# A change to a kernel

A Trainium2 kernel in raw Bass. Each change is traced through the code before it is run; then its result is given, and at the end why.

## The inputs

The reference program's inputs, by name, type and shape:

~~~text
x: float32 [8, 112, 256]
ctx_768: float32 [8, 375, 192]
L0_attn_W_in: float32 [256, 1160]
L0_attn_W_out: float32 [512, 256]
L0_attn_dt_bias: float32 [8]
L0_attn_A_log: float32 [8]
L0_attn_D_skip: float32 [8]
L0_attn_norm_weight: float32 [512]
L0_xattn_Wq: float32 [256, 1024]
L0_xattn_Wk: float32 [192, 1024]
L0_xattn_Wv: float32 [192, 1024]
L0_xattn_Wo: float32 [1024, 256]
L0_xattn_bo: float32 [256]
L0_ffn_Wg: float32 [256, 8]
L0_ffn_W1: float32 [8, 256, 512]
L0_ffn_W2: float32 [8, 512, 256]
L1_attn_wq: float32 [256, 64]
L1_attn_bq: float32 [64]
L1_attn_wqc: float32 [64, 128]
L1_attn_bqc: float32 [128]
L1_attn_wqr: float32 [256, 128]
L1_attn_bqr: float32 [128]
L1_attn_wkv: float32 [256, 64]
L1_attn_bkv: float32 [64]
L1_attn_wkr: float32 [256, 128]
L1_attn_bkr: float32 [128]
L1_attn_wkc: float32 [64, 128]
L1_attn_bkc: float32 [128]
L1_attn_wv: float32 [64, 256]
L1_attn_bv: float32 [256]
L1_attn_wo: float32 [256, 256]
L1_attn_bo: float32 [256]
L1_xattn_Wq: float32 [256, 1024]
L1_xattn_Wk: float32 [192, 1024]
L1_xattn_Wv: float32 [192, 1024]
L1_xattn_Wo: float32 [1024, 256]
L1_xattn_bo: float32 [256]
L1_ffn_base_w: float32 [256, 256]
L1_ffn_base_b: float32 [256]
L1_ffn_lora_A: float32 [256, 8]
L1_ffn_lora_B: float32 [8, 8, 256]
L1_ffn_router_w: float32 [8, 256]
L1_ffn_router_b: float32 [8]
~~~

## The kernel

This version passes the check below. Parts that the changes do not touch are left out, as marked.

~~~python
from contextlib import ExitStack
import numpy as np
import concourse.bass as bass
from concourse import mybir
F32 = mybir.dt.float32
F32R = mybir.dt.float32r
BF16 = mybir.dt.bfloat16
ALU = mybir.AluOpType
ACT = mybir.ActivationFunctionType
AX_X = mybir.AxisListType.X
EXP_LN = "natural_log_exp_and_others"
B, T, D = 8, 112, 256
N = B * T
S, DC = 375, 192
KD = D // 128
ST, SP_ = 3, S // 3
SE = S + 1
CB = DC - 128
EPS = 1e-5
# ... lines 20 to 24 left out
INNER = 1024
# ... lines 26 to 30 left out
C_ID = 0
# ... lines 32 to 56 left out
    inv = 1.0 / np.float32(10000.0) ** (np.arange(PAIRS, dtype=np.float32) / np.float32(PAIRS))
# ... lines 58 to 63 left out
def accumulate(pe, out, pairs):
    last = None
    for k, (lhs, rhs) in enumerate(pairs):
        last = pe.matmul(out, lhs, rhs, start=(k == 0), stop=(k == len(pairs) - 1))
    return last
# ... lines 69 to 73 left out
def wait_past(eng, sem, value):
    if not isinstance(value, int) or value > 0:
        eng.wait_ge(sem, value)
class Chain:
    def __init__(self, eng, sem, links):
        self.eng, self.sem, self.links, self.item, self.done = eng, sem, links, 0, links
    def start(self, item):
        assert self.done == self.links, f"{self.sem.name}: {self.done} links"
        self.item, self.done = item, 0
    def resume(self, item, done):
        self.item, self.done = item, done
    def link(self, ins):
        self.done += 1
        ins.then_inc(self.sem, 1)
        self.eng.wait_ge(self.sem, self.item * self.links + self.done)
# ... lines 89 to 108 left out
class Core:
    def __init__(self, nc, ctx):
        self.nc = nc
        self.phase_sems = []
        sb = lambda name, shape: ctx.enter_context(nc.sbuf_tensor(name, shape, F32))
        self.x = sb("x", [T, B, D])
        self.xt = sb("xt", [128, KD, N])
        self.const = sb("const", [128, C_END])
        self.rows = sb("rows", [T, R_END])
        self.bank = [ctx.enter_context(nc.psum_tensor(f"bank{k}", [128, 512], F32)) for k in range(8)]
        self.loaded = ctx.enter_context(nc.semaphore("const_loaded"))
        self.wq, self.wk, self.wv = sb("wq", [128, KD, INNER]), sb("wk", [128, 2, INNER]), sb("wv", [128, 2, INNER])
        self.wo, self.bo = sb("wo", [128, INNER // 128, D]), sb("bo", [T, D])
        self.xw_loaded = ctx.enter_context(nc.semaphore("cross_weights_loaded"))
# ... lines 123 to 128 left out
    def sem(self, name):
        self.phase_sems.append(self.nc.alloc_semaphore(name=name))
        return self.phase_sems[-1]
# ... lines 132 to 156 left out
    def load_lora_weights(self, sp, d):
        w = self.lora_w
        for at, end, n in ((0, D, "base_wt"), (D, D + E1, "router_wt"), (D + E1, W_LORA, "lora_a")):
            sp.dma_start(w[:, :, at:end], d[n].rearrange("(c p) n -> p c n", p=128)).then_inc(self.lora_loaded, 16)
        sp.dma_start(self.lora_bias[:, :], d["ffn_bias"]).then_inc(self.lora_loaded, 16)
        sp.dma_start(self.lora_b[:, :], d["lora_b"]).then_inc(self.lora_loaded, 16)
    def c(self, rows, start, width):
        return self.const[0:rows, start:start + width]
def project_time_and_gate(core, d, zs, dt, dta, cosine, sine):
    nc = core.nc
    bank = core.bank
    with ExitStack() as ctx:
        sb = lambda name, shape: ctx.enter_context(nc.sbuf_tensor(name, shape, F32))
# ... lines 170 to 181 left out
        angles_ready, act_chain, dve_chain = core.sem("angles_ready"), core.sem("p1_act"), core.sem("p1_dve")
# ... lines 183 to 265 left out
    bank = core.bank
    with ExitStack() as ctx:
        sb = lambda name, shape: ctx.enter_context(nc.sbuf_tensor(name, shape, F32))
        pair = lambda name, shape: [sb(f"{name}{p}", shape) for p in range(2)]
# ... lines 270 to 282 left out
        res, normed = sb("res", [T, D]), sb("normed", [T, D])
        stats, mv, rstd, pad = sb("stats", [T, 6]), sb("mv", [T, 2]), sb("rstd", [T, 1]), sb("pad", [T, 1])
        sem = lambda name: core.sem("ss_" + name)
# ... lines 286 to 289 left out
        turned, turned_copied = sem("turned"), sem("turned_copied")
        scores_ready, mix_ready, y_ready, y2_ready = sem("scores_ready"), sem("mix_ready"), sem("y_ready"), sem("y2_ready")
        yt_ready, yt_copied, rms_ready, out_ready = sem("yt_ready"), sem("yt_copied"), sem("rms_ready"), sem("out_ready")
        var_ready, rstd_ready, normed_ready, nt_ready, nt_copied = (
            sem("var_ready"), sem("rstd_ready"), sem("normed_ready"), sem("nt_ready"), sem("nt_copied"))
        front_chain, middle_chain, end_chain, act_chain = sem("dve_front"), sem("dve_middle"), sem("dve_end"), sem("act")
        with nc.Block() as block:
            @block.sync
            def _(sp):
                def load(i, p):
                    wait_past(sp, xs_ready, i - 1)
                    sp.dma_start(xt_in[p][:, :, :], d["xt_items"][i].rearrange("(c p) n -> p c n", p=128)).then_inc(x_loaded[p], 16)
                core.load_cross_weights(sp, d, 0)
                with sp.Fori(1, B // 2) as k:
                    load(2 * k, 0)
                    load(2 * k + 1, 1)
# ... lines 306 to 333 left out
                def scores(i):
                    pe.wait_ge(turned_copied, 2 * i + 2)
                    wait_past(pe, yt_copied, i)
                    for h in range(H0):
                        half = slice(h % 2 * NS, (h % 2 + 1) * NS)
                        last = pe.matmul(bank[7 * (1 - h % 2)][0:T, h // 2 * T:(h // 2 + 1) * T], rot_t[half, 0, h // 2, :],
                                         rot_t[half, 1, h // 2, :], start=True, stop=True)
                    last.then_inc(scores_ready, 1)
                def weigh(i, p):
                    pe.wait_ge(mix_ready, i + 1)
                    pe.wait_ge(xdt_ready, i + 1)
                    for h in range(H0):
                        last = pe.matmul(bank[5][0:T, h * P0:(h + 1) * P0], mix[:, h, :], xs_dt[p][:, h * P0:(h + 1) * P0],
                                         start=True, stop=True)
                    last.then_inc(y_ready, 1)
# ... lines 349 to 412 left out
                def copy_turned(i):
                    dve.wait_ge(turned, i + 1)
                    wait_past(dve, scores_ready, i)
                    dve.tensor_copy(rot_t[:, 1, :, :], bank[6][:, 0:4 * T].rearrange("n (m t) -> n m t", m=4)).then_inc(turned_copied, 1)
# ... lines 417 to 441 left out
                def normalize(i):
                    dve.wait_ge(rstd_ready, i + 1)
                    chain_e.link(dve.tensor_scalar(normed[:, :], res[:, :], mv[:, 0:1], rstd[:, :], ALU.subtract, ALU.mult))
                    dve.sem_inc(normed_ready, 1)
                    chain_e.link(dve.tensor_copy(core.x[:, i, :], normed[:, :]))
# ... lines 447 to 468 left out
                def copy_turned(i):
                    act.wait_ge(turned, i + 1)
                    wait_past(act, scores_ready, i)
                    act.copy(rot_t[:, 0, :, :], bank[5][:, 0:4 * T].rearrange("n (m t) -> n m t", m=4)).then_inc(turned_copied, 1)
# ... lines 473 to 502 left out
                def deviation(i):
                    act.wait_ge(var_ready, i + 1)
                    chain.link(act.activation(rstd[:, :], mv[:, 1:2], ACT.Ln))
                    chain.link(act.activation(rstd[:, :], rstd[:, :], ACT.Exp, scale=-0.5))
                    act.sem_inc(rstd_ready, 1)
# ... lines 508 to 539 left out
def cross_attention(core, d, layer):
    nc = core.nc
    G, DH = ((16, 64), (8, 128))[layer]
    PER = 128 // DH
    U = G // PER
    SCALE = DH ** -0.5
    M = INNER // 128
    HU = U // 2
    bank = core.bank
    RA, RB, OUT, NT = "ra", "rb", "out", "nt"
# ... lines 550 to 574 left out
        return next(n for b, n, kind, a in jobs(u, heads, front, tail) if kind == what)
# ... lines 576 to 580 left out
    with ExitStack() as ctx:
        sb = lambda name, shape: ctx.enter_context(nc.sbuf_tensor(f"x{layer}_{name}", shape, F32))
        sbr = lambda name, shape: ctx.enter_context(nc.sbuf_tensor(f"x{layer}_{name}", shape, F32R))
        pair = lambda name, shape: [sb(f"{name}{p}", shape) for p in range(2)]
        pair_r = lambda name, shape: [sbr(f"{name}{p}", shape) for p in range(2)]
        ctx_t = pair("ctx_t", [128, 2, SE])
        rest_high = sbr("rest_high", [128, SE])
        ctx_high, ctx_low, ctx_rest = pair_r("ctx_high", [128, SE]), pair_r("ctx_low", [128, SE]), pair_r("ctx_rest", [128, SE])
        w_high, w_low, w_rest, w_rest_low = (
            {n: sbr(f"w{n}_{part}", [128, INNER]) for n in "kv"} for part in ("high", "low", "rest", "rest_low"))
        kt, v, qt = pair("kt", [128, M, S]), pair("v", [SP_, ST, INNER]), pair("qt", [128, M, T])
        prob = pair("prob", [T, S])
        prob_t = [[sb(f"prob_t{p}{e}", [SP_, ST, T]) for e in range(PER)] for p in range(2)]
        negmax, total, inv = sb("negmax", [T, G]), sb("total", [T, G]), sb("inv", [T, INNER])
        inv_head = sb("inv_head", [T, G])
        r_sb, ot = pair("r_sb", [128, HU, T]), sb("ot", [128, M, T])
        res, normed = sb("res", [T, D]), sb("normed", [T, D])
        stats, mv, rstd, pad = sb("stats", [T, 6]), sb("mv", [T, 2]), sb("rstd", [T, 1]), sb("pad", [T, 1])
        sem = lambda name: core.sem(f"x{layer}_{name}")
        ctx_loaded = [sem("ctx_loaded0"), sem("ctx_loaded1")]
        job_ready, job_used = [sem("job_ready0"), sem("job_ready1")], [sem("job_used0"), sem("job_used1")]
        s_ready, max_ready, p_ready, pt_ready, pt_copied, pv_done = (
            sem("s_ready"), sem("max_ready"), sem("p_ready"), sem("pt_ready"), sem("pt_copied"), sem("pv_done"))
        inv_head_ready, inv_ready, ot_ready = sem("inv_head_ready"), sem("inv_ready"), sem("ot_ready")
        var_ready, rstd_ready, normed_ready = sem("var_ready"), sem("rstd_ready"), sem("normed_ready")
        dve_chain, act_chain = sem("dve"), sem("act")
        split_chain, split_done, w_rounded, w_split = sem("split_chain"), sem("split_done"), sem("w_rounded"), sem("w_split")
        bias_added = sem("bias_added")
        S_BANK = lambda u, e: bank[2 + (e if PER == 2 else u % 2)]
        T_BANK = lambda u, e: bank[4 + (e if PER == 2 else u % 2)]
# ... lines 611 to 623 left out
        with nc.Block() as block:
            @block.sync
            def _(sp):
                for i in range(B):
                    if i >= 2:
                        sp.wait_ge(split_done, i - 1)
                    sp.dma_start(ctx_t[i % 2][:, :, :], d["ctx_t"][i].rearrange("(c p) n -> p c n", p=128)).then_inc(ctx_loaded[i % 2], 16)
                if layer == 1:
                    core.load_lora_weights(sp, d)
# ... lines 633 to 670 left out
            def _(pe):
# ... lines 672 to 692 left out
                def weigh(i, u, p):
# ... lines 694 to 697 left out
                    at = u % HU * T
# ... lines 699 to 704 left out
                def job(i, p, b, n, kind, a):
                    q = 1 - p
                    heads, out = parts(i)[0], bank[b]
# ... lines 708 to 738 left out
                def round_(i, p):
                    heads, front, tail = parts(i)
# ... lines 741 to 757 left out
            def empty(eng, i, p, b, n, kind, a, copy):
                q, src = 1 - p, bank[b]
# ... lines 760 to 771 left out
            def _(dve):
                chain = Chain(dve, dve_chain, 5)
                def copy(out, in_, scale):
                    if scale is None:
                        return dve.tensor_copy(out, in_)
                    return dve.tensor_scalar(out, in_, scale, None, ALU.mult)
                def row_max(i, u):
                    for e in range(PER):
                        g = u * PER + e
                        if e == 0:
                            dve.wait_ge(s_ready, i * U + u + 1)
                        dve.tensor_reduce(negmax[:, g:g + 1], S_BANK(u, e)[0:T, 0:S], AX_X, ALU.max, negate=True).then_inc(max_ready, 1)
                def copy_turned(i, u):
                    for e in range(PER):
                        dve.wait_ge(pt_ready, (i * U + u) * PER + e + 1)
                        dve.tensor_copy(prob_t[u % 2][e][:, :, :], T_BANK(u, e)[0:SP_, 0:ST * T]
                                        .rearrange("s (k t) -> s k t", k=ST)).then_inc(pt_copied, 1)
# ... lines 789 to 792 left out
                def divide(i, half, n):
                    dve.wait_ge(pv_done, i * U + (half + 1) * HU)
                    dve.wait_ge(job_used[0], n)
                    dve.tensor_tensor(ot[:, half * HU:(half + 1) * HU, :], bank[6 + half][:, 0:HU * T].rearrange("d (m t) -> d m t", m=HU),
                                      r_sb[half][:, :, :], ALU.mult).then_inc(ot_ready, 1)
                def residual(i, n):
                    chain.start(i - 1)
                    dve.wait_ge(job_ready[1], n + 1)
                    dve.tensor_tensor(res[:, :], bank[1][0:T, 0:D], core.x[:, i - 1, :], ALU.add).then_inc(job_used[1], 1)
                    dve.wait_ge(job_used[1], n + 1)
# ... lines 803 to 806 left out
                    dve.sem_inc(var_ready, 1)
                def normalize(i):
                    dve.wait_ge(rstd_ready, i)
                    chain.link(dve.tensor_scalar(normed[:, :], res[:, :], mv[:, 0:1], rstd[:, :], ALU.subtract, ALU.mult))
                    dve.sem_inc(normed_ready, 1)
                    chain.link(dve.tensor_copy(core.x[:, i - 1, :], normed[:, :]))
                def round_(i, p):
                    heads, front, tail = parts(i)
                    for u in range(U):
# ... lines 816 to 829 left out
                        for b, n, kind, a in jobs(u, heads, front, tail):
                            if b == 1 and kind == OUT:
                                residual(i, before(i, 1) + n)
                            elif b == 1:
                                empty(dve, i, p, b, n, kind, a, copy).then_inc(job_used[1], 1)
# ... lines 835 to 838 left out
                for n, (name, w) in enumerate((("k", core.wk), ("v", core.wv))):
                    dve.wait_ge(w_rounded, n + 1)
                    dve.tensor_tensor(w_low[name][:, :], w[:, 0, :], w_high[name][:, :].bitcast(F32), ALU.subtract)
                    dve.tensor_tensor(w_rest_low[name][:, :], w[:, 1, :], w_rest[name][:, :].bitcast(F32),
                                      ALU.subtract).then_inc(w_split, 1)
                dve.wait_ge(bias_added, 1)
                rounds(dve, round_)
            @block.scalar
            def _(act):
                chain = Chain(act, act_chain, 1)
                def copy(out, in_, scale):
                    if scale is None:
                        return act.copy(out, in_)
                    return act.activation(out, in_, ACT.Copy, scale=scale)
                def exps(i, u):
                    for e in range(PER):
                        g = u * PER + e
                        act.wait_ge(max_ready, (i * U + u) * PER + e + 1)
                        act.activation(PROB(u, e)[:, :], S_BANK(u, e)[0:T, 0:S], ACT.Exp, bias=negmax[:, g:g + 1],
                                       accum_out=total[:, g:g + 1]).then_inc(p_ready, 1)
                def deviation(i):
                    chain.start(i - 1)
                    act.wait_ge(var_ready, i)
                    chain.link(act.activation(rstd[:, :], mv[:, 1:2], ACT.Ln))
                    act.activation(rstd[:, :], rstd[:, :], ACT.Exp, scale=-0.5).then_inc(rstd_ready, 1)
                def round_(i, p):
                    heads, front, tail = parts(i)
                    for u in range(U):
                        if heads:
                            if u + 1 < U:
                                exps(i, u + 1)
                            elif front:
                                exps(i + 1, 0)
                        if tail and u == U_OUT + 1:
                            deviation(i)
                        for b, n, kind, a in jobs(u, heads, front, tail):
                            if b == 0:
                                empty(act, i, p, b, n, kind, a, copy).then_inc(job_used[0], 1)
                    if front and not heads:
                        exps(i + 1, 0)
                act.preload_act_table_set(EXP_LN)
                act.wait_ge(core.xw_loaded, 80 * (layer + 1))
                for name, w in (("k", core.wk), ("v", core.wv)):
# ... lines 882 to 887 stand in the diff
    chain.link(dve.memset(pad[:, :], 0.0))
    for i in range(B):
        dve.bn_aggr(mv[:, i, :], stats[:, i, :])
    chain.link(dve.memset(pad[:, :], 0.0))
    dve.tensor_scalar(mv[:, :, 1:2], mv[:, :, 1:2], EPS, None, ALU.add).then_inc(ready, 1)
def mixture(core, d):
    nc = core.nc
    bank = core.bank
    HALF = N // 2
    HI = B // 2
    with ExitStack() as ctx:
        sb = lambda name, shape: ctx.enter_context(nc.sbuf_tensor("moe_" + name, shape, F32))
        sbr = lambda name, shape: ctx.enter_context(nc.sbuf_tensor("moe_" + name, shape, F32R))
        pair = lambda name, shape: [sb(f"{name}{p}", shape) for p in range(2)]
        pair_r = lambda name, shape: [sbr(f"{name}{p}", shape) for p in range(2)]
# ... lines 903 to 911 left out
        stats, mv, rstd, pad = sb("stats", [T, B, 6]), sb("mv", [T, B, 2]), sb("rstd", [T, B, 1]), sb("pad", [T, 1])
        sem = lambda name: core.sem("moe_" + name)
        wg_loaded, w_loaded = sem("wg_loaded"), [sem("w_loaded0"), sem("w_loaded1")]
        logits_ready, shifted_ready, e_ready = sem("logits_ready"), sem("shifted_ready"), sem("e_ready")
# ... lines 916 to 919 left out
        var_ready, rstd_ready, normed_ready, nt_ready = sem("var_ready"), sem("rstd_ready"), sem("normed_ready"), sem("nt_ready")
        dve_chain, act_chain = sem("dve"), sem("act")
# ... lines 922 to 931 left out
        with nc.Block() as block:
            @block.sync
            def _(sp):
# ... lines 935 to 946 left out
            def _(pe):
                def hidden(e, p, half):
                    for m in range(FM):
                        c = 2 * FM * e + FM * half + m
                        wait_past(pe, h_used, c - FM + 1)
                        rows, cols = slice(m * 128, (m + 1) * 128), slice(half * HALF, (half + 1) * HALF)
# ... lines 953 to 956 left out
                def outputs(e, p, half):
                    pe.wait_ge(low_done, 2 * FM * e + FM * (half + 1))
                    for b in range(HI // 2):
                        pe.wait_ge(y_used, HI * e + HI // 2 * half + b + 1)
# ... lines 961 to 984 left out
                ident = core.c(128, C_ID, 128)
                pe.wait_ge(normed_ready, 1)
                for b in range(B // 2):
                    for u in range(2):
                        for c in range(KD):
                            at = (u * KD + c) * T
# ... lines 991 to 993 left out
            def _(dve):
# ... lines 995 to 999 left out
                wide = lambda n: per[n][:, :].unsqueeze(2).broadcast_to([T, B, E0])
# ... lines 1001 to 1030 left out
                def add(e, half):
# ... lines 1032 to 1136 left out
    bank = core.bank
    W = W_LORA
    with ExitStack() as ctx:
        sb = lambda name, shape, dt=F32: ctx.enter_context(nc.sbuf_tensor("lora_" + name, shape, dt))
        w, bias, lora_b = core.lora_w, core.lora_bias, core.lora_b
# ... lines 1142 to 1144 left out
        top, total, inv = sb("top", [T, B]), sb("total", [T, B]), sb("inv", [T, B])
        gm, gm_t = sb("gm", [T, B, E1, RK]), sb("gm_t", [E1 * RK, B, T])
        stats, mv, rstd, pad = sb("stats", [T, B, 6]), sb("mv", [T, B, 2]), sb("rstd", [T, B, 1]), sb("pad", [T, 1])
        sem = lambda name: core.sem("lora_" + name)
        loaded, base_ready, shifted_ready, e_ready, gm_ready = (
            core.lora_loaded, sem("base_ready"), sem("shifted_ready"), sem("e_ready"), sem("gm_ready"))
        base_used, gmt_ready, gmt_copied, low_ready = sem("base_used"), sem("gmt_ready"), sem("gmt_copied"), sem("low_ready")
        var_ready, rstd_ready, out_ready, stored = sem("var_ready"), sem("rstd_ready"), sem("out_ready"), sem("stored")
        dve_chain, act_chain = sem("dve"), sem("act")
        with nc.Block() as block:
            @block.sync
            def _(sp):
                for i in range(B):
                    sp.wait_ge(out_ready, i + 1)
                    sp.dma_start(out[i], core.x[:, i, :]).then_inc(stored, 16)
                sp.wait_ge(stored, 16 * B)
# ... lines 1161 to 1227 left out
def latent_attention(core, d):
    nc = core.nc
    bank = core.bank
    HALF, HI = N // 2, B // 2
    AUG = HD1 + 1
    GB = 4
    NG = H1 // GB
    with ExitStack() as whole:
# ... lines 1236 to 1238 left out
        wv, wo, rows = core.la_wv, core.la_wo, core.la_rows
        sem = lambda name: core.sem("la_" + name)
# ... lines 1241 to 1303 left out
        with ExitStack() as ctx:
# ... lines 1305 to 1312 left out
            inv, o, ot = sb("inv", [T, H1, 1]), sb("o", [T, D]), sb("ot", [128, KD, T])
            res, normed = sb("res", [T, D]), sb("normed", [T, D])
            stats, mv, rstd, pad = sb("stats", [T, 6]), sb("mv", [T, 2]), sb("rstd", [T, 1]), sb("pad", [T, 1])
# ... lines 1316 to 1322 left out
            with nc.Block() as block:
# ... lines 1324 to 1341 left out
                def _(pe):
                    ident = core.c(128, C_ID, 128)
                    def scores(i, p, j):
                        if j == 0:
                            pe.wait_ge(sep_ready, i + 1)
                        wait_past(pe, s_used, NG * (i - 1) + j + 1 if not isinstance(i, int) or i else 0)
                        heads = slice(j % 2 * GB, (j % 2 + 1) * GB)
                        pe.matmul(bank[j][0:T, 0:GB * T], q[p][:, j // 2, :],
                                  k_sep[p][:, j // 2, heads, :].rearrange("d h t -> d (h t)"), start=True, stop=True).then_inc(s_ready, 1)
# ... lines 1351 to 1353 left out
                    def turn(i, j):
                        pe.wait_ge(e_done, NG * i + j + 1)
                        wait_past(pe, et_copied, NG * i + j - 1)
                        for hh in range(GB):
                            last = pe.transpose(bank[5 + j % 2][0:T, hh * T:(hh + 1) * T], prob[j % 2][:, hh, :], ident[0:T, 0:T])
                        last.then_inc(et_ready, 1)
                    def weigh(i, p, j):
# ... lines 1361 to 1408 left out
                def _(dve):
# ... lines 1410 to 1435 left out
                    def residual(i):
# ... lines 1437 to 1443 left out
                        dve.tensor_scalar(mv[:, 1:2], mv[:, 1:2], EPS, None, ALU.add).then_inc(var_ready, 1)
                    def normalize(i):
                        dve.wait_ge(rstd_ready, i + 1)
                        chain_e.link(dve.tensor_scalar(normed[:, :], res[:, :], mv[:, 0:1], rstd[:, :], ALU.subtract, ALU.mult))
                        dve.sem_inc(normed_ready, 1)
                        dve.tensor_copy(core.x[:, i, :], normed[:, :])
# ... lines 1450 to 1468 left out
                def _(act):
                    chain = Chain(act, act_chain, 1)
                    act.preload_act_table_set(EXP_LN)
                    def exps(i, j):
                        act.wait_ge(masked_ready, NG * i + j + 1)
                        wait_past(act, et_ready, NG * i + j - 1)
                        act.activation(prob[j % 2][:, :, :], masked[j % 2][:, :, :], ACT.Exp, scale=HD1 ** -0.5).then_inc(e_done, 1)
                    def copy_turned(i, j):
                        act.wait_ge(et_ready, NG * i + j + 1)
                        act.copy(prob_t[j % 2][:, :, :], bank[5 + j % 2][0:T, 0:GB * T].rearrange("s (h t) -> s h t", h=GB)).then_inc(et_copied, 1)
                    def copy_output(i):
                        act.wait_ge(ot_ready, i + 1)
                        wait_past(act, out_ready, i)
                        act.copy(ot[:, :, :], bank[4][:, 0:KD * T].rearrange("d (c t) -> d c t", c=KD)).then_inc(ot_copied, 1)
                    def deviation(i):
                        chain.start(i)
                        act.wait_ge(var_ready, i + 1)
                        chain.link(act.activation(rstd[:, :], mv[:, 1:2], ACT.Ln))
                        act.activation(rstd[:, :], rstd[:, :], ACT.Exp, scale=-0.5).then_inc(rstd_ready, 1)
                    def copy_state(i):
                        act.wait_ge(nt_ready, i + 1)
                        act.copy(core.xt[:, :, bass.ts(i, T)], bank[4][:, 0:KD * T].rearrange("d (c t) -> d c t", c=KD)).then_inc(nt_copied, 1)
# ... lines 1491 to 1506 left out
def build(nc, d, out):
    with ExitStack() as ctx:
        core = Core(nc, ctx)
        with ExitStack() as layer:
            sb = lambda name, shape: layer.enter_context(nc.sbuf_tensor(name, shape, F32))
            core.w_in = sb("w_in", [128, KD, W_IN])
            core.w_out, core.w_norm = sb("w_out", [128, 4, D]), sb("w_norm", [128, 4])
            core.xt_in = [sb("xt_in0", [128, KD, T]), sb("xt_in1", [128, KD, T])]
            core.item_loaded = [core.sem("ss_item_loaded0"), core.sem("ss_item_loaded1")]
            core.state_loaded = core.sem("ss_state_loaded")
            zs = sb("zs", [T, B, DI])
            dt, dta = sb("dt", [T, B, H0]), sb("dta", [T, B, H0])
            cosine, sine = sb("cosine", [T, B * H0, PAIRS]), sb("sine", [T, B * H0, PAIRS])
            project_time_and_gate(core, d, zs, dt, dta, cosine, sine)
            state_space(core, d, zs, dt, dta, cosine, sine)
        core.free_semaphores()
# ... lines 1523 to 1529 stand in the diff
    "L0_ffn_W2", "L1_attn_wq", "L1_attn_wqc", "L1_attn_wqr", "L1_attn_wkv", "L1_attn_wkr", "L1_attn_wkc", "L1_attn_wv",
    "L1_attn_wo", "L1_xattn_Wq", "L1_xattn_Wk", "L1_xattn_Wv", "L1_xattn_Wo",
]
def _layout(inputs):
    a = {n: np.ascontiguousarray(inputs[n]) for n in inputs}
    row = lambda n: np.broadcast_to(a[n].reshape(1, -1), (T, a[n].size))
    d = {n: a[n] for n in _AS_THEY_ARE}
    d["x"] = a["x"]
    d["xt"] = a["x"].reshape(N, D).T
    d["xt_items"] = a["x"].transpose(0, 2, 1)
    twice = lambda m, axis: np.concatenate([m, np.take(m, np.arange(128, DC), axis=axis)], axis=axis)
    d["ctx_t"] = np.pad(twice(a["ctx_768"].transpose(0, 2, 1), 1), ((0, 0), (0, 0), (0, SE - S)))
# ... lines 1542 to 1544 left out
    d["rows"] = np.concatenate([row("L0_attn_dt_bias"), row("L0_attn_A_log"), row("L0_attn_D_skip")], axis=1)
# ... lines 1546 to 1548 left out
    turned = lambda n: np.concatenate([a[n][..., R1 // 2:], a[n][..., :R1 // 2]], axis=-1)
# ... lines 1550 to 1570 left out
~~~

## The check

Each version is built for the chip and then run in the instruction-level simulator with its race detector on. The run must end, and the outputs must be finite and agree with the reference within bounds. A version can fail by a data race, a semaphore race, a deadlock, NaN or inf, wrong values, a read of memory that it has not written, or a refusal by the build. The simulator fills memory that was never written with NaN and refuses most reads of bytes that still belong to an earlier tile.

## Change 1, to the kernel above

~~~diff
--- before.py
+++ after.py
@@ -882,6 +882,380 @@
                     act.copy(w_high[name][:, :], w[:, 0, :])
                     act.copy(w_rest[name][:, :], w[:, 1, :]).then_inc(w_rounded, 1)
                 rounds(act, round_)
+def wide_cross_attention(core, d):
+    nc = core.nc
+    layer = 1
+    G, DH = 8, 128
+    J = G // 2
+    SCALE = DH ** -0.5
+    M = G + J
+    bank = core.bank
+    QUERY, CTX_MAIN, CTX_REST, OUT, NT = "query", "ctx_main", "ctx_rest", "out", "nt"
+    TURNS = [("q", c, g) for c in range(KD) for g in range(2)] + [("k", 0, 0), ("k", 0, 1), ("k", 1, 0)]
+    FOLDS = [(c, g) for c in range(KD) for g in range(2)] + [(c, 2) for c in range(KD)]
+    first = [("turn", *t) for t in TURNS] + [("fold_a", *f) for f in FOLDS] + [(QUERY, 0, a) for a in range(6)]
+    second = [("turn", "v", 0, 0), ("turn", "v", 0, 1), ("turn", "v", 1, 0)] + [("fold_b", n) for n in range(6)] + [(CTX_MAIN, 0), (CTX_REST, 0)]
+    def jobs(i, u, late):
+        if u in (0, 1, 3) and not late:
+            m, a = i // 2 + 1, i % 2 * 3 + (0, 1, None, 2)[u]
+            return [(QUERY, m, a)] if m < B // 2 and i < B else []
+        if u == 0 and late and i + 1 < B:
+            return [(CTX_REST, i + 1)]
+        if u == 1 and late and i + 1 < B:
+            return [(CTX_MAIN, i + 1)]
+        if u == 2 and late and i > 0:
+            return [(OUT, i - 1)]
+        if u == 3 and late and i > 0:
+            return [(NT, i - 1)]
+        return []
+    number = {}
+    for job_ in [j for i in range(B + 1) for u in range(J) for late in range(2) for j in jobs(i, u, late)]:
+        number[job_] = len(number)
+    PRE = len(first) + len(second)
+    HALF = PRE // 2
+    assert PRE % 2 == 0
+    def pre_at(job_):
+        return (first + second).index(job_)
+    with ExitStack() as ctx:
+        sb = lambda name, shape: ctx.enter_context(nc.sbuf_tensor(f"x{layer}_{name}", shape, F32))
+        pair = lambda name, shape: [sb(f"{name}{p}", shape) for p in range(2)]
+        wq_t, wk_t, wv_t = sb("wq_t", [128, G, D]), sb("wk_t", [128, G, DC]), sb("wv_t", [128, G, DC])
+        w_a, w_b = sb("w_a", [128, KD, M, 128]), sb("w_b", [128, M, D])
+        ctx_t, cn = pair("ctx_t", [128, 2, SE]), pair("cn", [SP_, ST, DC])
+        qt = pair("qt", [128, M, 2 * T])
+        prob = [pair(f"prob{p}_", [T, S]) for p in range(2)]
+        pt = pair("pt", [SP_, ST, J, T])
+        ot = sb("ot", [128, 3, J, T])
+        negmax, total, inv = sb("negmax", [T, G]), sb("total", [T, G]), sb("inv", [T, G])
+        res, normed = sb("res", [T, D]), sb("normed", [T, D])
+        stats, mv, rstd, pad = sb("stats", [T, 6]), sb("mv", [T, 2]), sb("rstd", [T, 1]), sb("pad", [T, 1])
+        sem = lambda name: core.sem(f"x{layer}_{name}")
+        ctx_loaded = [sem("ctx_loaded0"), sem("ctx_loaded1")]
+        pre_ready, pre_used = [sem("pre_ready0"), sem("pre_ready1")], [sem("pre_used0"), sem("pre_used1")]
+        job_ready, job_used = sem("job_ready"), sem("job_used")
+        s_ready, max_ready, e_ready, inv_ready, p_ready, pt_ready, pt_copied, pv_done = (
+            sem("s_ready"), sem("max_ready"), sem("e_ready"), sem("inv_ready"), sem("p_ready"), sem("pt_ready"),
+            sem("pt_copied"), sem("pv_done"))
+        ot_act, ot_dve = sem("ot_act"), sem("ot_dve")
+        var_ready, rstd_ready, normed_ready = sem("var_ready"), sem("rstd_ready"), sem("normed_ready")
+        dve_chain, act_chain, bias_added = sem("dve"), sem("act"), sem("bias_added")
+        JOB, S_BANK, T_BANK, U_BANK = bank[0], bank[1:3], bank[3:5], bank[5:8]
+        PRE_BANK = [bank[0], bank[7]]
+        with nc.Block() as block:
+            @block.sync
+            def _(sp):
+                for i in range(B):
+                    if i >= 2:
+                        sp.wait_ge(s_ready, (i - 1) * J)
+                    sp.dma_start(ctx_t[i % 2][:, :, :], d["ctx_t"][i].rearrange("(c p) n -> p c n", p=128)).then_inc(ctx_loaded[i % 2], 16)
+                core.load_lora_weights(sp, d)
+            @block.gpsimd
+            def _(pool):
+                pool.wait_ge(core.xw_loaded, 80 * (layer + 1))
+                pool.tensor_tensor(core.x[:, :, :], core.x[:, :, :], core.bo[:, :].unsqueeze(1).broadcast_to([T, B, D]),
+                                   ALU.add).then_inc(bias_added, 1)
+            @block.tensor
+            def _(pe):
+                ident = core.c(128, C_ID, 128)
+                def prepare(n, job_):
+                    out, kind = PRE_BANK[n % 2], job_[0]
+                    wait_past(pe, pre_used[n % 2], n // 2)
+                    if kind == "turn":
+                        _, name, c, g = job_
+                        w = dict(q=core.wq, k=core.wk, v=core.wv)[name]
+                        rows = 128 if name == "q" or c == 0 else CB
+                        for k in range(512 // rows):
+                            h = 4 * g + k
+                            last = pe.transpose(out[:, k * rows:(k + 1) * rows], w[0:rows, c, h * 128:(h + 1) * 128], ident[0:rows, 0:rows])
+                    elif kind == "fold_a":
+                        _, c, g = job_
+                        if c == 0 and g == 0:
+                            for b in range(2):
+                                pe.wait_ge(pre_used[b], (len(TURNS) + 1 - b) // 2)
+                        cols = slice(0, 128) if g < 2 else slice(128, DC)
+                        wide = cols.stop - cols.start
+                        for k in range(512 // wide):
+                            h = (4 * g + k) % G
+                            last = pe.matmul(out[:, k * wide:(k + 1) * wide], wq_t[:, h, c * 128:(c + 1) * 128], wk_t[:, h, cols],
+                                             start=True, stop=True)
+                    elif kind == "fold_b":
+                        if job_[1] == 0:
+                            for b in range(2):
+                                pe.wait_ge(pre_used[b], (pre_at(job_) + 1 - b) // 2)
+                        for k in range(2):
+                            at = 2 * job_[1] + k
+                            if at < G:
+                                last = pe.matmul(out[:, k * D:(k + 1) * D], wv_t[:, at, 0:128], core.wo[:, at, :], start=True, stop=True)
+                            else:
+                                for e in range(2):
+                                    h = 2 * (at - G) + e
+                                    last = pe.matmul(out[e * CB:(e + 1) * CB, k * D:(k + 1) * D], wv_t[:, h, 128:DC], core.wo[:, h, :],
+                                                     start=True, stop=True)
+                    else:
+                        if kind == QUERY and job_[2] == 0:
+                            for b in range(2):
+                                pe.wait_ge(pre_used[b], (n + 1 - b) // 2)
+                        if kind == CTX_MAIN:
+                            pe.wait_ge(ctx_loaded[0], 16)
+                        last = work(out, job_)
+                    last.then_inc(pre_ready[n % 2], 1)
+                def work(out, job_):
+                    kind, i = job_[0], job_[1]
+                    if kind == QUERY:
+                        for k in range(2):
+                            at = 2 * job_[2] + k
+                            last = accumulate(pe, out[:, k * 2 * T:(k + 1) * 2 * T], [
+                                (w_a[:, c, at, :], core.xt[:, c, 2 * i * T:(2 * i + 2) * T]) for c in range(KD)])
+                    elif kind == CTX_MAIN:
+                        for k in range(ST):
+                            last = pe.transpose(out[0:SP_, k * 128:(k + 1) * 128], ctx_t[i % 2][:, 0, k * SP_:(k + 1) * SP_], ident)
+                    elif kind == CTX_REST:
+                        for k in range(ST):
+                            last = pe.transpose(out[0:SP_, k * CB:(k + 1) * CB], ctx_t[i % 2][0:CB, 1, k * SP_:(k + 1) * SP_],
+                                                ident[0:CB, 0:CB])
+                    elif kind == OUT:
+                        last = accumulate(pe, out[0:T, 0:D], [
+                            (ot[:, e, j, :], w_b[:, 2 * j + e if e < 2 else G + j, :]) for e in range(3) for j in range(J)])
+                    else:
+                        for c in range(KD):
+                            last = pe.transpose(out[:, c * T:(c + 1) * T], normed[:, c * 128:(c + 1) * 128], ident[0:T, 0:T])
+                    return last
+                def job(job_):
+                    kind, i = job_[0], job_[1]
+                    if number[job_] == 0:
+                        pe.wait_ge(pre_used[0], HALF)
+                    else:
+                        pe.wait_ge(job_used, number[job_])
+                    if kind in (CTX_MAIN, CTX_REST):
+                        pe.wait_ge(ctx_loaded[i % 2], 16 * (i // 2 + 1))
+                    elif kind == OUT:
+                        pe.wait_ge(ot_act, 2 * i + 2)
+                        pe.wait_ge(ot_dve, 2 * i + 2)
+                    elif kind == NT:
+                        pe.wait_ge(normed_ready, i + 1)
+                    work(JOB, job_).then_inc(job_ready, 1)
+                def scores(i, j):
+                    q, c = qt[i // 2 % 2], ctx_t[i % 2]
+                    query = slice(i % 2 * T, (i % 2 + 1) * T)
+                    wait_past(pe, e_ready, (i * J + j) * 2)
+                    if j == 0:
+                        pe.wait_ge(ctx_loaded[i % 2], 16 * (i // 2 + 1))
+                        if i == 0:
+                            for b in range(2):
+                                pe.wait_ge(pre_used[b], (len(first) + 1 - b) // 2)
+                        elif i % 2 == 0:
+                            pe.wait_ge(job_used, number[(QUERY, i // 2, 5)] + 1)
+                    for e in range(2):
+                        pe.matmul(S_BANK[e][0:T, 0:S], q[:, 2 * j + e, query], c[:, 0, 0:S], start=True, stop=False)
+                    for e in range(2):
+                        rows = slice(e * CB, (e + 1) * CB)
+                        last = pe.matmul(S_BANK[e][0:T, 0:S], q[rows, G + j, query], c[rows, 1, 0:S], start=False, stop=True)
+                    last.then_inc(s_ready, 1)
+                def turn(i, j):
+                    w = i * J + j
+                    wait_past(pe, pt_copied, 2 * w)
+                    for e in range(2):
+                        pe.wait_ge(p_ready, 2 * w + e + 1)
+                        for k in range(ST):
+                            last = pe.transpose(T_BANK[e][0:SP_, k * T:(k + 1) * T], prob[w % 2][e][:, k * SP_:(k + 1) * SP_], ident[0:T, 0:T])
+                        last.then_inc(pt_ready, 1)
+                def weigh(i, half):
+                    pe.wait_ge(pt_copied, 2 * (i * J + 2 * half + 2))
+                    wait_past(pe, ot_act, 2 * i + half)
+                    wait_past(pe, ot_dve, 2 * i + half)
+                    if i == 0:
+                        for b in range(2):
+                            pe.wait_ge(pre_used[b], HALF)
+                    elif half == 0:
+                        pe.wait_ge(job_used, number[(CTX_MAIN, i)] + 1)
+                    cols, heads, c = slice(half * 2 * T, (half + 1) * 2 * T), slice(2 * half, 2 * half + 2), cn[i % 2]
+                    turned = lambda e, k: pt[e][:, k, heads, :].rearrange("s j t -> s (j t)")
+                    for e in range(2):
+                        accumulate(pe, U_BANK[e][:, cols], [(c[:, k, 0:128], turned(e, k)) for k in range(ST)])
+                    for k in range(ST):
+                        for e in range(2):
+                            last = pe.matmul(U_BANK[2][e * CB:(e + 1) * CB, cols], c[:, k, 128:DC], turned(e, k),
+                                             start=(k == 0), stop=(k == ST - 1))
+                    last.then_inc(pv_done, 1)
+                pe.wait_ge(core.xw_loaded, 80 * (layer + 1))
+                for n, job_ in enumerate(first):
+                    prepare(n, job_)
+                scores(0, 0)
+                for n, job_ in enumerate(second):
+                    prepare(len(first) + n, job_)
+                for i in range(B + 1):
+                    for u in range(J):
+                        if i < B and u + 1 < J:
+                            scores(i, u + 1)
+                        elif i + 1 < B and u + 1 == J:
+                            scores(i + 1, 0)
+                        for job_ in jobs(i, u, 0):
+                            job(job_)
+                        if i < B:
+                            turn(i, u)
+                        if u == 0 and i > 0:
+                            weigh(i - 1, 1)
+                        if u == 2 and i < B:
+                            weigh(i, 0)
+                        for job_ in jobs(i, u, 1):
+                            job(job_)
+            def empty(job_, src, copy):
+                kind, i = job_[0], job_[1]
+                if kind == "turn":
+                    _, name, c, g = job_
+                    w = dict(q=wq_t, k=wk_t, v=wv_t)[name]
+                    if name == "q":
+                        return copy(w[:, 4 * g:4 * g + 4, c * 128:(c + 1) * 128], src[:, :].rearrange("n (h d) -> n h d", h=4), None)
+                    if c == 0:
+                        return copy(w[:, 4 * g:4 * g + 4, 0:128], src[:, :].rearrange("n (h d) -> n h d", h=4), None)
+                    return copy(w[:, :, 128:DC], src[:, :].rearrange("n (h d) -> n h d", h=G), None)
+                if kind == "fold_a":
+                    _, c, g = job_
+                    return copy(w_a[:, c, 4 * g:4 * g + 4, :], src[:, :].rearrange("d (m n) -> d m n", m=4), SCALE)
+                if kind == "fold_b":
+                    return copy(w_b[:, 2 * i:2 * i + 2, :], src[:, :].rearrange("d (m n) -> d m n", m=2), None)
+                if kind == QUERY:
+                    a = job_[2]
+                    return copy(qt[i % 2][:, 2 * a:2 * a + 2, :], src[:, 0:4 * T].rearrange("d (m t) -> d m t", m=2), None)
+                if kind == CTX_MAIN:
+                    return copy(cn[i % 2][:, :, 0:128], src[0:SP_, 0:ST * 128].rearrange("s (k d) -> s k d", k=ST), None)
+                if kind == CTX_REST:
+                    return copy(cn[i % 2][:, :, 128:DC], src[0:SP_, 0:ST * CB].rearrange("s (k d) -> s k d", k=ST), None)
+                assert kind == NT
+                return copy(core.xt[:, :, bass.ts(i, T)], src[:, 0:2 * T].rearrange("d (c t) -> d c t", c=KD), None)
+            def following(i, u):
+                if u + 1 < J:
+                    return (i, u + 1) if i < B else None
+                return (i + 1, 0) if i + 1 < B else None
+            @block.vector
+            def _(dve):
+                chain = Chain(dve, dve_chain, 5)
+                def copy(out, in_, scale):
+                    if scale is None:
+                        return dve.tensor_copy(out, in_)
+                    return dve.tensor_scalar(out, in_, scale, None, ALU.mult)
+                def row_max(i, j):
+                    dve.wait_ge(s_ready, i * J + j + 1)
+                    for e in range(2):
+                        g = 2 * j + e
+                        dve.tensor_reduce(negmax[:, g:g + 1], S_BANK[e][0:T, 0:S], AX_X, ALU.max, negate=True).then_inc(max_ready, 1)
+                def copy_turned(i, j):
+                    for e in range(2):
+                        dve.wait_ge(pt_ready, 2 * (i * J + j) + e + 1)
+                        dve.tensor_copy(pt[e][:, :, j, :], T_BANK[e][0:SP_, 0:ST * T].rearrange("s (k t) -> s k t", k=ST)).then_inc(pt_copied, 1)
+                def normalize_heads(i, j):
+                    w = i * J + j
+                    dve.wait_ge(e_ready, 2 * w + 2)
+                    dve.reciprocal(inv[:, 2 * j:2 * j + 2], total[:, 2 * j:2 * j + 2]).then_inc(inv_ready, 1)
+                    dve.wait_ge(inv_ready, w + 1)
+                    for e in range(2):
+                        g = 2 * j + e
+                        dve.tensor_scalar(prob[w % 2][e][:, :], prob[w % 2][e][:, :], inv[:, g:g + 1], None, ALU.mult).then_inc(p_ready, 1)
+                def collect(i, half):
+                    cols = slice(half * 2 * T, (half + 1) * 2 * T)
+                    dve.wait_ge(pv_done, 2 * i + half + 1)
+                    if i > 0 and half == 0:
+                        dve.wait_ge(job_ready, number[(OUT, i - 1)] + 1)
+                    dve.tensor_copy(ot[:, 1, 2 * half:2 * half + 2, :], U_BANK[1][:, cols].rearrange("d (j t) -> d j t", j=2)).then_inc(ot_dve, 1)
+                def residual(i):
+                    chain.start(i)
+                    n = number[(OUT, i)]
+                    dve.wait_ge(job_ready, n + 1)
+                    dve.tensor_tensor(res[:, :], JOB[0:T, 0:D], core.x[:, i, :], ALU.add).then_inc(job_used, 1)
+                    dve.wait_ge(job_used, n + 1)
+                    chain.link(dve.bn_stats(stats[:, :], res[:, :]))
+                    dve.memset(pad[:, :], 0.0)
+                    chain.link(dve.bn_aggr(mv[:, :], stats[:, :]))
+                    chain.link(dve.tensor_scalar(mv[:, 1:2], mv[:, 1:2], EPS, None, ALU.add))
+                    dve.sem_inc(var_ready, 1)
+                def normalize(i):
+                    dve.wait_ge(rstd_ready, i + 1)
+                    chain.link(dve.tensor_scalar(normed[:, :], res[:, :], mv[:, 0:1], rstd[:, :], ALU.subtract, ALU.mult))
+                    dve.sem_inc(normed_ready, 1)
+                    chain.link(dve.tensor_copy(core.x[:, i, :], normed[:, :]))
+                def prepared(n, job_):
+                    if n % 2 == 1:
+                        dve.wait_ge(pre_ready[1], n // 2 + 1)
+                        empty(job_, PRE_BANK[1], copy).then_inc(pre_used[1], 1)
+                for n, job_ in enumerate(first):
+                    prepared(n, job_)
+                row_max(0, 0)
+                dve.wait_ge(bias_added, 1)
+                for n, job_ in enumerate(second):
+                    prepared(len(first) + n, job_)
+                normalize_heads(0, 0)
+                for i in range(B + 1):
+                    for u in range(J):
+                        after = following(i, u)
+                        if after:
+                            row_max(*after)
+                        if i < B:
+                            copy_turned(i, u)
+                        if u == 0 and i > 0:
+                            collect(i - 1, 1)
+                        if u == 3 and i > 0:
+                            normalize(i - 1)
+                        if after:
+                            normalize_heads(*after)
+                        if u == 2 and i > 0:
+                            residual(i - 1)
+                        if u == 2 and i < B:
+                            collect(i, 0)
+            @block.scalar
+            def _(act):
+                chain = Chain(act, act_chain, 1)
+                def copy(out, in_, scale):
+                    if scale is None:
+                        return act.copy(out, in_)
+                    return act.activation(out, in_, ACT.Copy, scale=scale)
+                def exps(i, j):
+                    w = i * J + j
+                    for e in range(2):
+                        g = 2 * j + e
+                        act.wait_ge(max_ready, 2 * w + e + 1)
+                        act.activation(prob[w % 2][e][:, :], S_BANK[e][0:T, 0:S], ACT.Exp, bias=negmax[:, g:g + 1],
+                                       accum_out=total[:, g:g + 1]).then_inc(e_ready, 1)
+                def collect(i, half):
+                    cols = slice(half * 2 * T, (half + 1) * 2 * T)
+                    act.wait_ge(pv_done, 2 * i + half + 1)
+                    if i > 0 and half == 0:
+                        act.wait_ge(job_ready, number[(OUT, i - 1)] + 1)
+                    act.copy(ot[:, 0, 2 * half:2 * half + 2, :], U_BANK[0][:, cols].rearrange("d (j t) -> d j t", j=2))
+                    act.copy(ot[:, 2, 2 * half:2 * half + 2, :], U_BANK[2][:, cols].rearrange("d (j t) -> d j t", j=2)).then_inc(ot_act, 1)
+                def deviation(i):
+                    chain.start(i)
+                    act.wait_ge(var_ready, i + 1)
+                    chain.link(act.activation(rstd[:, :], mv[:, 1:2], ACT.Ln))
+                    act.activation(rstd[:, :], rstd[:, :], ACT.Exp, scale=-0.5).then_inc(rstd_ready, 1)
+                def prepared(n, job_):
+                    if n % 2 == 0:
+                        act.wait_ge(pre_ready[0], n // 2 + 1)
+                        empty(job_, PRE_BANK[0], copy).then_inc(pre_used[0], 1)
+                def drain(job_):
+                    act.wait_ge(job_ready, number[job_] + 1)
+                    empty(job_, JOB, copy).then_inc(job_used, 1)
+                act.preload_act_table_set(EXP_LN)
+                for n, job_ in enumerate(first):
+                    prepared(n, job_)
+                exps(0, 0)
+                for n, job_ in enumerate(second):
+                    prepared(len(first) + n, job_)
+                for i in range(B + 1):
+                    for u in range(J):
+                        after = following(i, u)
+                        if after:
+                            exps(*after)
+                        for job_ in jobs(i, u, 0):
+                            drain(job_)
+                        if u == 0 and i > 0:
+                            collect(i - 1, 1)
+                        if u == 2 and i < B:
+                            collect(i, 0)
+                        if u == 2 and i > 0:
+                            deviation(i - 1)
+                        if u != 2:
+                            for job_ in jobs(i, u, 1):
+                                drain(job_)
 def norm_statistics(dve, chain, core, mv, stats, pad, ready):
     for i in range(B):
         dve.bn_stats(stats[:, i, :], core.x[:, i, :])
@@ -1523,7 +1897,7 @@
         cross_attention(core, d, 0)
         mixture(core, d)
         latent_attention(core, d)
-        cross_attention(core, d, 1)
+        wide_cross_attention(core, d)
         low_rank_experts(core, d, out)
 _AS_THEY_ARE = [
     "L0_attn_W_in", "L0_attn_W_out", "L0_xattn_Wq", "L0_xattn_Wk", "L0_xattn_Wv", "L0_xattn_Wo", "L0_ffn_Wg", "L0_ffn_W1",
~~~

### Trace

1. Inventory, in diff order.
 - Hunk 1 adds `wide_cross_attention`.
   - Job tables: `TURNS`, `FOLDS`, `first`, `second`, `jobs`, `number`.
   - SBUF: `wq_t`, `wk_t`, `wv_t`, `w_a`, `w_b`, `ctx_t`, `cn`, `qt`, `prob`, `pt`, `ot` and small tiles.
   - Semaphores: `ctx_loaded[2]`, `pre_ready/pre_used[2]`, `job_ready/job_used`, the softmax chain, `ot_act`, `ot_dve`, the norm chain and `bias_added`.
   - PSUM: `JOB`=0, `S_BANK`=1,2, `T_BANK`=3,4, `U_BANK`=5,6,7, `PRE_BANK`=0,7.
   - Programs: sync, gpsimd, tensor, vector, scalar.
 - Hunk 2 replaces `cross_attention(core, d, 1)` by `wide_cross_attention(core, d)`.

2. Constants: G=8, J=4, M=12. `TURNS` has 7 entries, `FOLDS` 6, queries 6, so `first` is 19. `second` is 3+6+2=11. PRE=30 and HALF=15, so the assertion on evenness holds.

3. Space. Per partition the large tiles are 8192+6144+6144+12288+12288+6016+4608+21504+6000+10752+5376 = 99312 bytes, plus about 2 KiB of small ones. The replaced layer held `kt` 24000, `v` 24576, eight split weights 32768, ctx parts 10528, `qt` 7168 and more, over 99 KiB already. There is no growth to sum further.

4. Do the folds have the right algebra? `fold_a` multiplies `wq_t[:, h, c chunk]` (K=dh) by `wk_t[:, h, cols]`, giving [D rows, context channels]. For g=2 the width is 64, eight heads 0..7 fill 512 columns, and `w_a[:, c, 8:12, :]` takes them in pairs. A query for `at`=8+j thus has head 2j in rows 0-63 and 2j+1 in rows 64-127. `ctx_t` chunk 1 repeats channels 128..191 in both halves through `twice`, so `rows = slice(e * CB, ...)` matches. `fold_b` for at=8..11 puts heads 2j+e in the same layout, and OUT pairs `ot[:, 2, j]` with `w_b[:, G + j]`. The values agree.

5. PSUM groups. In `scores` the two rest matmuls use row tiles 0 and 64 but write different banks, 1 and 2. In `weigh`, the interleaved groups on `U_BANK[2]` lie in partitions 0-63 and 64-127. The Trainium skill's PSUM page says `first_mm` clears the bank only on the quadrants written, so neither group disturbs the other. Columns reach 448, within 512.

6. Prologue waits. The first fold is n=7: it waits pre_used[0]≥4 and pre_used[1]≥3, matching n=0,2,4,6 and 1,3,5. The first query, n=13, waits 7 and 6. `scores(0, 0)` waits 10 and 9 of 19. `fold_b` 0 is n=22 and waits 11 and 11. ACT handles even n and DVE odd n, in order, and between them `row_max(0,0)` and `exps(0,0)` follow `scores(0,0)`. The prologue runs through.

7. Are `prob` and `pt` protected? `exps` of window w waits `max_ready`; `row_max` of w stands after `copy_turned` of w-2 on DVE, which waited `pt_ready` of w-2, so the PE has read that `prob` slot. `copy_turned(i+1, 0)` rewrites a part of `pt` after `collect(i, 0)` waited `pv_done`. `ot` half 0 is guarded by the wait on `job_ready` for OUT(i-1). `cn[(i+1)%2]` is refilled by a job issued after `weigh(i-1,1)`. These accesses are ordered.

8. Number the loop jobs by `jobs(i, u, late)`:
 - i=0: u0 QUERY(1,0)=0, CTX_REST 1=1; u1 QUERY(1,1)=2, CTX_MAIN 1=3; u3 QUERY(1,2)=4.
 - i=1: u0 QUERY(1,3)=5, CTX_REST 2=6; u1 QUERY(1,4)=7, CTX_MAIN 2=8; u2 late OUT(0)=9; u3 QUERY(1,5)=10, then NT(0)=11.

 The entry at i=1, u=3 comes from `i % 2 * 3 + (0, 1, None, 2)[u]` = 3+2 = 5, with late=0.

9. First trip of the PE loop, i=0. u0: `scores(0,1)` waits e_ready≥2, then job 0 waits pre_used[0]≥15, both met. ACT issues `exps(0,1)` and then drains job 0. u3: `scores(1,0)` waits e_ready≥8 and `ctx_loaded[1]`≥16; i=1 is neither 0 nor even, so no query wait is taken. QUERY(1,2) then follows. The trip completes.

10. Does the i=1 trip also complete? At u=0, CTX_REST 2 waits `ctx_loaded[0]`≥32; that load waits s_ready≥4, already reached. u=1 and u=2 proceed: OUT(0) waits ot_act≥2 and ot_dve≥2, supplied by `collect(0,1)` at u=0. `residual(0)` drains job 9, so job_used=10.

11. At i=1, u=3, u+1==J sends the PE into `scores(2, 0)` first, by `elif i + 1 < B and u + 1 == J: scores(i + 1, 0)`. With j=0 and i=2 even, it executes `pe.wait_ge(job_used, number[(QUERY, i // 2, 5)] + 1)`, which is job_used≥11. Only jobs 0..9 have been issued, so `job_used` can reach at most 10. Job 10 is QUERY(1,5), and its matmuls come from `for job_ in jobs(i, u, 0): job(job_)`, printed after the `scores` branch in the same trip.

12. Can another engine supply the eleventh increment? `job_used` rises only in ACT's `drain` and DVE's `residual`. ACT's `drain` of QUERY(1,5) first waits job_ready≥11, which needs the PE matmul behind the blocked wait. ACT stands even earlier, in `exps(2,0)`, waiting for max_ready≥17; DVE is in `row_max(2,0)`, waiting s_ready≥9, which is `scores(2,0)` itself. The Trainium skill's advanced page has the sequencer reading its stream in order, and its tensor page allows only weight loads to pull ahead, so a later matmul does not pass this wait. The cycle closes on every schedule.

13. Remaining places. The DVE chain has 3 links in `residual` and 2 in `normalize`, matching 5; the ACT chain has one. GpSimd touches only SBUF. QUERY(m) reads `core.xt` items 2m and 2m+1 before NT rewrites them. Two engines increment `job_used`, but each job is issued only after all earlier drains, which orders the increments.

14. Weighing: operands, banks and data ordering found no fault met before the second item's end. The wait for job_used≥11 ahead of the job that produces it is certain. The forecast is a hang with the PE stopped before `scores(2, 0)`, ACT and DVE waiting behind it.

Verdict before the run: it deadlocks (chance of passing: 2 in 100).

### Result

The version deadlocked.

~~~text
DeadlockException: Deadlock detected!
simulate(): machine quiescent with 54 timeline(s) still parked — deadlock:
  core 0 I-6302: parked on SemWait { wait: SyncWait { sync_type: semaphore, id: 194, ant_name: Some("x1_s_ready"), wait_mode: sem_ge_imm, wait_value: Some(12), wait_reg: None }, receive_overhead_ns: 0 }
  core 0 I-6698: parked on SemWait { wait: SyncWait { sync_type: semaphore, id: 193, ant_name: Some("x1_job_used"), wait_mode: sem_ge_imm, wait_value: Some(11), wait_reg: None }, receive_overhead_ns: 29 }
  core 0 I-7646: parked on SemWait { wait: SyncWait { sync_type: semaphore, id: 194, ant_name: Some("x1_s_ready"), wait_mode: sem_ge_imm, wait_value: Some(9), wait_reg: None }, receive_overhead_ns: 7 }
[cut]
~~~

## Trying a fix

Step 11 found it: PE is parked on `x1_job_used` 11, while `x1_s_ready` 9 is DVE's and 12 is SP's for load 4; the rest is cut. As the wait is written, QUERY(m, 5) must precede `scores(2 * m, 0)`; issuing the third query at u=2 keeps every engine's order.

~~~diff
--- before.py
+++ after.py
@@ -897,6 +897,6 @@
     second = [("turn", "v", 0, 0), ("turn", "v", 0, 1), ("turn", "v", 1, 0)] + [("fold_b", n) for n in range(6)] + [(CTX_MAIN, 0), (CTX_REST, 0)]
     def jobs(i, u, late):
-        if u in (0, 1, 3) and not late:
-            m, a = i // 2 + 1, i % 2 * 3 + (0, 1, None, 2)[u]
+        if u < 3 and not late:
+            m, a = i // 2 + 1, i % 2 * 3 + u
             return [(QUERY, m, a)] if m < B // 2 and i < B else []
         if u == 0 and late and i + 1 < B:
~~~

QUERY(1, 5) becomes job 9 and OUT(0) job 10, so `scores(2, 0)` waits for 10, which ACT's drain at u=2 supplies. All programs and `number` share `jobs`, so counts stay consistent, and ACT drains early jobs at u=2 too. OUT(0) then waits for that drain, which needs nothing later from PE. No memory is added. A race or value fault hidden behind the hang is the remaining risk, and it looks small. Chance of passing: 88 in 100.

The patched version passed the check.

The pass confirms that the cyclic wait is gone and that no second fault that the check can find hid behind it; the patched version was not run on a chip. The patch cures the fault. It gives up the query's place at u=3, so OUT now also waits for that drain. "keeps every engine's order" is false of the jobs: QUERY(1,5) and OUT(0) swap 10 and 9. "All programs and `number` share `jobs`" is false: only the tensor and scalar programs call it, and vector reads `number`. Another place is the early-job loops, put before `scores` on the PE and before `exps` on ACT; this was not run.

## Why change 1 failed

A wait can be met only if what it counts does not stand behind it in the same engine's stream, directly or through another engine. The rule comes from the code's issue order, with the in-order streams that step 12 names. Before the change, layer 1 ran `cross_attention`, in which neither this wait nor this job table existed. A chip would hang too (not run): no engine can supply the missing increment.

The trace in hindsight. The forecast was right and by the real cause. Steps 8 to 12 decided it, and the deciding steps hold. The message confirms the PE's wait and the count that step 12 gave for DVE; the ACT wait on max_ready 17 is not in the printed part. The space sum of 99312 bytes, the prologue waits 4 and 3, 7 and 6, 10 and 9, 11 and 11, and the chain links 3 plus 2 recount the same. The pass of the patched version agrees with the trace's clean findings on space, PSUM groups and buffer reuse. Its job numbers differ from step 8 at i=0 to 1 only in that QUERY(1,5) is now 9 and OUT(0) 10.

To carry over. When work is software-pipelined so that the next item's first step is issued early, number the jobs by hand. For each trip where a wait is taken, check that nothing the awaited count needs, on this engine or through another, is issued after that wait on the waiting engine (here the first such trip is `i=1`, `u=3`, where `scores(2, 0)` is issued).
